# A change to a kernel

A Trainium2 kernel in Tile for eight cores. Each change is traced through the code before it is run; then its result is given, and at the end why.

## The inputs

From the reference program:

~~~python
kernel_name = 'mk_decoder_postln_d1_seqx_r4_87f8f8'
~~~

The reference program's inputs, by name, type and shape, before any split over the cores:

~~~text
x: bfloat16 [4, 512, 512]
ctx_1024: bfloat16 [4, 512, 256]
L0_attn_q_weight: bfloat16 [512, 512]
L0_attn_k_weight: bfloat16 [512, 512]
L0_attn_v_weight: bfloat16 [512, 512]
L0_attn_o_weight: bfloat16 [512, 512]
L0_attn_q_bias: bfloat16 [512]
L0_attn_k_bias: bfloat16 [512]
L0_attn_v_bias: bfloat16 [512]
L0_attn_o_bias: bfloat16 [512]
L0_xattn_Wq: bfloat16 [128, 256]
L0_xattn_bq: bfloat16 [128]
L0_xattn_Wk: bfloat16 [128, 256]
L0_xattn_bk: bfloat16 [128]
L0_ffn_w_gate: bfloat16 [2048, 512]
L0_ffn_w_up: bfloat16 [2048, 512]
L0_ffn_w_down: bfloat16 [512, 2048]
~~~

## The kernel

This version passes the check below.

~~~python
from contextlib import ExitStack
import numpy as np
import ml_dtypes
import concourse.bass as bass
import concourse.tile as tile
from concourse import mybir
F32 = mybir.dt.float32
BF = mybir.dt.bfloat16
FP = mybir.dt.float16
ALU = mybir.AluOpType
ACTF = mybir.ActivationFunctionType
AX = mybir.AxisListType
GROUPS = [list(range(8))]
MAGIC = 12582912.0
SNAP = 12.0
EIGHT = ("core_a", "core_b", "hbm")
def input_shard_spec():
    return {
        "x": (("core_a", "core_b"), None, None),
        "ctx_1024": (("core_a", "core_b"), None, None),
        "L0_attn_q_weight": (EIGHT, None),
        "L0_attn_k_weight": (EIGHT, None),
        "L0_attn_v_weight": (EIGHT, None),
        "L0_attn_o_weight": (EIGHT, None),
        "L0_ffn_w_gate": (EIGHT, None),
        "L0_ffn_w_up": (EIGHT, None),
        "L0_ffn_w_down": (None, EIGHT),
    }
def _had(n):
    h = np.ones((1, 1), np.float32)
    while h.shape[0] < n:
        h = np.block([[h, h], [h, -h]])
    return h
def kernel(tc, ins, outs):
    nc = tc.nc
    V, A, G, T, SY = nc.vector, nc.scalar, nc.gpsimd, nc.tensor, nc.sync
    out = outs[0]
    bf = ml_dtypes.bfloat16
    half = nc.sync.partition_id() % 2
    with (
        tc.sbuf_pool(name="cst", bufs=1) as cp,
        tc.sbuf_pool(name="keep", bufs=1) as kp,
        tc.sbuf_pool(name="rot", bufs=2) as rp,
        tc.psum_pool(name="psbig", bufs=2) as pbig,
        tc.psum_pool(name="psst", bufs=3) as pst,
        tc.psum_pool(name="pspv", bufs=1) as ppv,
    ):
        es = ExitStack()
        wp = es.enter_context(tc.sbuf_pool(name="work", bufs=1))
        tp = es.enter_context(tc.sbuf_pool(name="rot2", bufs=2))
        def big():
            return pbig.tile([128, 1024], F32, name="big")
        def st():
            return pst.tile([128, 512], F32, name="st")
        misc = st
        def const(arr, name, dt):
            d = nc.inline_tensor(arr, name=name + "_d")
            t = cp.tile(list(arr.shape), dt, name=name)
            SY.dma_start(out=t[:], in_=d[:])
            return t
        wnat = kp.tile([128, 2, 512], BF, name="wnat")
        for sl, lo, n in ((0, 0, "q"), (0, 64, "k"), (1, 0, "v"), (1, 64, "o")):
            A.dma_start(out=wnat[lo:lo + 64, sl, :], in_=ins[f"L0_attn_{n}_weight"][:, :])
        xn = kp.tile([128, 4, 512], BF, name="xn")
        xin = ins["x"]
        SY.dma_start(out=xn[:, 0:2, :], in_=xin[0, bass.ds(half * 256, 256), :].rearrange("(t p) c -> p t c", p=128))
        SY.dma_start(out=xn[:, 2:4, :], in_=xin[0, bass.ds((1 - half) * 256, 256), :].rearrange("(t p) c -> p t c", p=128))
        idb = const(np.eye(128, dtype=bf), "idb", BF)
        idh = const(np.eye(128, dtype=np.float16), "idh", FP)
        idf = const(np.eye(128, dtype=np.float32), "idf", F32)
        cn = wp.tile([128, 4, 256], BF, name="cn")
        A.dma_start(out=cn[:], in_=ins["ctx_1024"][0].rearrange("(t p) c -> p t c", p=128))
        xwn = wp.tile([128, 2, 256], BF, name="xwn")
        A.dma_start(out=xwn[:, 0, :], in_=ins["L0_xattn_Wq"][:, :])
        A.dma_start(out=xwn[:, 1, :], in_=ins["L0_xattn_Wk"][:, :])
        xb = wp.tile([128, 2], BF, name="xb")
        with nc.allow_non_contiguous_dma(reason="one value per partition"):
            A.dma_start(out=xb[:, 0:1], in_=ins["L0_xattn_bq"][:].rearrange("(p o) -> p o", o=1))
            A.dma_start(out=xb[:, 1:2], in_=ins["L0_xattn_bk"][:].rearrange("(p o) -> p o", o=1))
        bias_bc = wp.tile([128, 2, 512], BF, name="bias_bc")
        for i, n in enumerate("qk"):
            SY.dma_start(out=bias_bc[64 * i:64 * i + 64, 0, :], in_=ins[f"L0_attn_{n}_bias"][:].partition_broadcast(64))
        SY.dma_start(out=bias_bc[0:64, 1, :], in_=ins["L0_attn_v_bias"][:].partition_broadcast(64))
        ob_bc = kp.tile([128, 512], BF, name="ob_bc")
        SY.dma_start(out=ob_bc[:], in_=ins["L0_attn_o_bias"][:].partition_broadcast(128))
        wf = wp.tile([128, 6, 512], BF, name="wf")
        A.dma_start(out=wf[:, 0:2, :], in_=ins["L0_ffn_w_gate"].rearrange("(t p) c -> p t c", p=128))
        A.dma_start(out=wf[:, 2:4, :], in_=ins["L0_ffn_w_up"].rearrange("(t p) c -> p t c", p=128))
        A.dma_start(out=wf[:, 4:6, :].rearrange("p a (b c) -> p (a b) c", b=2), in_=ins["L0_ffn_w_down"].rearrange("(t p) c -> p t c", p=128))
        indn = np.zeros((64, 512), np.float32)
        for i in range(2):
            for c in range(8):
                indn[32 * i + c, c * 64:(c + 1) * 64] = 1
        indn = np.concatenate([indn, indn])
        ind = const(indn.astype(bf), "ind", BF)
        indf = const(np.repeat(np.eye(8, dtype=np.float32), 64, axis=1), "indf", F32)
        pln = np.zeros((8, 128), np.float32)
        mk = np.zeros((128, 5), np.float32)
        for i in range(4):
            for c in range(8):
                pln[c, 32 * i + c] = 1
        pr_ = np.arange(128)
        mk[:, 0] = -1.0 * (pr_ % 32 >= 16)
        mk[:, 1] = pr_ % 32 < 16
        mk[:, 2] = pr_ % 32 == 16
        mk[:, 3] = -1.0 * (pr_ % 64 >= 32)
        plc = const(pln, "plc", F32)
        mask = const(mk, "mask", F32)
        pwn = np.zeros((128, 14), np.float32)
        pwn[:, 0:7] = 2.0 ** -np.arange(1, 8)
        pwn[:, 7:14] = 2.0 ** np.arange(0, 7)
        pw = const(pwn, "pw", F32)
        h512 = const(_had(512).reshape(4, 128, 512).transpose(1, 0, 2).astype(bf).copy(), "h512", BF)
        ones = cp.tile([128, 128], F32, name="ones")
        V.memset(ones[:], 1.0)
        def qscale(pool, t, n, nm, P=128):
            y = pool.tile([P, n], F32, name=nm + "y")
            e = pool.tile([P, n], F32, name=nm + "e")
            s = pool.tile([P, n], F32, name=nm + "s")
            rs = pool.tile([P, n], F32, name=nm + "r")
            V.tensor_scalar(out=y[:], in0=t, scalar1=float(np.float32(1) / np.float32(7)), scalar2=None, op0=ALU.mult)
            V.scalar_tensor_tensor(out=e[:], in0=y[:], scalar=8.0, in1=t, op0=ALU.mult, op1=ALU.subtract)
            V.tensor_tensor(out=e[:], in0=e[:], in1=y[:], op=ALU.subtract)
            V.scalar_tensor_tensor(out=s[:], in0=e[:], scalar=-1.0 / 7.0, in1=y[:], op0=ALU.mult, op1=ALU.add)
            V.scalar_tensor_tensor(out=e[:], in0=s[:], scalar=8.0, in1=t, op0=ALU.mult, op1=ALU.subtract)
            V.tensor_tensor(out=e[:], in0=e[:], in1=s[:], op=ALU.subtract)
            V.scalar_tensor_tensor(out=e[:], in0=t, scalar=2.0 ** -23 / 3.5, in1=e[:], op0=ALU.mult, op1=ALU.is_lt)
            V.tensor_scalar(out=e[:], in0=e[:], scalar1=-(2.0 ** -21), scalar2=1.0, op0=ALU.mult, op1=ALU.add)
            V.tensor_scalar(out=s[:], in0=s[:], scalar1=1e-9, scalar2=None, op0=ALU.max)
            V.reciprocal(out=rs[:], in_=s[:])
            V.tensor_tensor(out=rs[:], in0=rs[:], in1=e[:], op=ALU.mult)
            return s, rs
        wt = wp.tile([128, 2], F32, name="wt")
        V.tensor_reduce(out=wt[:], in_=wnat[:], axis=AX.X, op=ALU.max, apply_absolute_value=True)
        ws, wrs = qscale(wp, wt[:], 2, "w")
        wv_ = wp.tile([128, 1024], F32, name="t4")
        wv = wv_[:].rearrange("p (a b) -> p a b", a=2)
        wq = wp.tile([128, 2, 512], BF, name="wq")
        for sl in range(2):
            V.tensor_scalar(out=wv[:, sl, :], in0=wnat[:, sl, :], scalar1=wrs[:, sl:sl + 1], scalar2=SNAP, op0=ALU.mult, op1=ALU.add)
        V.tensor_scalar(out=wv, in0=wv, scalar1=MAGIC - SNAP, scalar2=MAGIC, op0=ALU.add, op1=ALU.subtract)
        V.tensor_copy(out=wq[:, 0, :], in_=wv[:, 0, :])
        V.tensor_copy(out=wq[0:64, 1, :], in_=wv[0:64, 1, :])
        wraw = wp.tile([128, 512], BF, name="wraw")
        G.tensor_copy(out=wraw[0:64, :], in_=wnat[0:64, 1, :])
        for e in range(2):
            def perm(t):
                return t.rearrange("p (a h e d) -> p a h e d", a=4, h=4, e=2)[:, :, :, e, :]
            def nat(t):
                return t.rearrange("p (a e h d) -> p a e h d", a=4, h=4, e=2)[:, :, e, :, :]
            V.tensor_scalar(out=perm(wq[64:128, 1, :]), in0=nat(wv[64:128, 1, :]), scalar1=ws[64:128, 1:2], scalar2=None, op0=ALU.mult)
            G.tensor_copy(out=perm(wraw[64:128, :]), in_=nat(wnat[64:128, 1, :]))
        winv = wp.tile([128, 2], F32, name="winv")
        V.reciprocal(out=winv[:], in_=ws[:])
        mine0 = wp.tile([128, 4, 256], BF, name="mine0")
        mineT = wp.tile([128, 4, 4, 64], BF, name="mineT")
        mine1 = wp.tile([128, 4, 128], BF, name="mine1")
        for j, src in enumerate((wq[:, 0, :], wnat[:, 0, :], wq[:, 1, :], wraw[:])):
            pt = st()
            ptb = pt[:].bitcast(BF)
            for kt in range(4):
                T.transpose(ptb[:, kt * 128:(kt + 1) * 128], src[:, kt * 128:(kt + 1) * 128], idb[:])
            if j == 0:
                for e in range(2):
                    A.copy(out=mine0[:].rearrange("p k (h e d) -> p (k h) e d", e=2, d=16)[:, :, e, :],
                           in_=ptb[:, 0:512].rearrange("p (k d) -> p k d", d=16))
            elif j == 1:
                A.copy(out=mine1[:].rearrange("p a b -> p (a b)"), in_=ptb[:, 0:512])
            else:
                for e in range(2):
                    A.copy(out=mineT[:, 2 * (j - 2) + e], in_=ptb[:, 0:512].rearrange("p (k e d) -> p k e d", k=4, e=2)[:, :, e, :])
        dg = wp.tile([128, 2, 128], F32, name="dg")
        for sl in range(2):
            V.tensor_scalar(out=dg[:, sl, :], in0=idf[:], scalar1=winv[:, sl:sl + 1], scalar2=None, op0=ALU.mult)
        pi = misc()
        T.matmul(pi[:, 0:256], ones[:], dg[:].rearrange("p a b -> p (a b)"), start=True, stop=True)
        small = wp.tile([128, 128], F32, name="small")
        V.tensor_copy(out=small[0:64, 0:64], in_=pi[0:64, 0:64])
        V.tensor_copy(out=small[64:128, 0:64], in_=pi[64:128, 64:128])
        V.tensor_copy(out=small[:, 64:128], in_=pi[:, 128:192])
        asum = wp.tile([128, 3], F32, name="asum")
        g1 = wp.tile([128, 6, 512], BF, name="g1")
        for j in range(3):
            A.activation(g1[:, 2 * j:2 * j + 2, :].rearrange("p a b -> p (a b)"), wf[:, 2 * j:2 * j + 2, :].rearrange("p a b -> p (a b)"), ACTF.Abs, accum_out=asum[:, j:j + 1])
        W0 = wp.tile([128, 8, 4, 256], BF, name="W0")
        W1 = wp.tile([128, 8, 4, 128], BF, name="W1")
        WV = wp.tile([128, 8, 4, 64], BF, name="WV")
        WVr = wp.tile([128, 8, 4, 64], BF, name="WVr")
        WO = kp.tile([128, 8, 4, 64], BF, name="WO")
        WOr = kp.tile([128, 8, 4, 64], BF, name="WOr")
        invg = wp.tile([128, 8, 2, 64], F32, name="invg")
        asg = kp.tile([128, 8, 3], F32, name="asg")
        dests = [W0, W1, WV, WVr, WO, WOr]
        srcs = [mine0[:], mine1[:], mineT[:, 0], mineT[:, 2], mineT[:, 1], mineT[:, 3]]
        with tc.collective(replica_groups=GROUPS, shared_outs=[w[:] for w in dests] + [invg[:], asg[:]], sems=8) as cc:
            def bc(dst, src, sem):
                cc.remote_dma_broadcast_einops(dst, src, remote_sem=cc.sems[sem], repeat="R p f -> S p R f")
            order = (1, 3, 0, 6, 2, 7, 4, 5)
            for j in order:
                if j == 7:
                    bc(asg[:], asum[:], 7)
                elif j == 6:
                    bc(invg[:].rearrange("p r a b -> p r (a b)"), small[:], 6)
                else:
                    bc(dests[j][:].rearrange("p r a b -> p r (a b)"), srcs[j].rearrange("p a b -> p (a b)"), j)
            for j in order:
                cc.wait_inc(cc.sems[j], 16, acquire=[(dests + [invg, asg])[j][:]])
        def bias_tiles(n, nm, pool):
            xz_ = kp.tile([128, 2048], F32, name="k8") if nm == "x" else pool.tile([128, n * 64], F32, name=nm + "xz")
            return (pool.tile([128, n], F32, name=nm + "mx"), pool.tile([128, n], F32, name=nm + "mn"), pool.tile([128, n], F32, name=nm + "cb"),
                    xz_[:, 0:n * 64].rearrange("p (a b) -> p a b", b=64))
        def bias_part(src3, tl, lo, n):
            mx, mn, cb = (t[:, lo:lo + n] for t in tl[:3])
            V.tensor_reduce(out=mx, in_=src3, axis=AX.X, op=ALU.max)
            V.tensor_reduce(out=mn, in_=src3, axis=AX.X, op=ALU.min)
            V.tensor_tensor(out=cb, in0=mx, in1=mn, op=ALU.add)
            V.tensor_scalar(out=cb, in0=cb, scalar1=0.5, scalar2=None, op0=ALU.mult)
            V.tensor_tensor(out=mx, in0=mx, in1=cb, op=ALU.subtract)
            V.tensor_tensor(out=mn, in0=cb, in1=mn, op=ALU.subtract)
            V.tensor_tensor(out=mx, in0=mx, in1=mn, op=ALU.max)
            V.tensor_tensor(out=tl[3][:, lo:lo + n, :], in0=src3, in1=cb.unsqueeze(2).to_broadcast([128, n, 64]), op=ALU.subtract)
        def decompose(tl, nch, nm, pool, deq):
            n = 4 * nch
            mx, mn, cb, xz = tl
            cm = pool.tile([128, nch], F32, name=nm + "cm")
            V.tensor_reduce(out=cm[:], in_=mx[:].rearrange("p (a c) -> p c a", a=4), axis=AX.X, op=ALU.max)
            p1 = misc()
            T.transpose(p1[0:nch, 0:128], cm[:], idf[:])
            tm = pool.tile([nch, 1], F32, name=nm + "tm")
            V.tensor_reduce(out=tm[:], in_=p1[0:nch, 0:128], axis=AX.X, op=ALU.max)
            s1, r1 = qscale(pool, tm[:], 1, nm, P=nch)
            d3 = pool.tile([nch, 3, nch], F32, name=nm + "d3")
            for i, q in enumerate((tm, s1, r1)):
                V.tensor_scalar(out=d3[:, i, :], in0=idf[0:nch, 0:nch], scalar1=q[:, 0:1], scalar2=None, op0=ALU.mult)
            p2 = misc()
            T.matmul(p2[:, 0:3 * nch], ones[0:nch, :], d3[:].rearrange("p a b -> p (a b)"), start=True, stop=True)
            tb = pool.tile([128, 3, nch], F32, name=nm + "tb")
            V.tensor_copy(out=tb[:].rearrange("p a b -> p (a b)"), in_=p2[:, 0:3 * nch])
            thr = pool.tile([128, nch, 7], F32, name=nm + "thr")
            V.tensor_tensor(out=thr[:], in0=tb[:, 0, :].unsqueeze(2).to_broadcast([128, nch, 7]),
                            in1=pw[:, 0:7].unsqueeze(1).to_broadcast([128, nch, 7]), op=ALU.mult)
            cmp = pool.tile([128, 4, nch, 7], F32, name=nm + "cmp")
            for a in range(4):
                V.tensor_tensor(out=cmp[:, a], in0=mx[:, a * nch:(a + 1) * nch].unsqueeze(2).to_broadcast([128, nch, 7]),
                                in1=thr[:], op=ALU.is_le)
            cmpf = cmp[:].rearrange("p a c j -> p (a c) j")
            V.tensor_tensor(out=cmpf, in0=cmpf, in1=pw[:, 7:14].unsqueeze(1).to_broadcast([128, n, 7]), op=ALU.mult)
            f = pool.tile([128, 4, nch], F32, name=nm + "f")
            ff = f[:].rearrange("p a c -> p (a c)")
            V.tensor_reduce(out=ff, in_=cmpf, axis=AX.X, op=ALU.add)
            V.tensor_scalar(out=ff, in0=ff, scalar1=1.0, scalar2=None, op0=ALU.add)
            invf = pool.tile([128, 4, nch], F32, name=nm + "if")
            V.reciprocal(out=invf[:].rearrange("p a c -> p (a c)"), in_=ff)
            if deq:
                V.tensor_tensor(out=invf[:], in0=invf[:], in1=tb[:, 1, :].unsqueeze(1).to_broadcast([128, 4, nch]), op=ALU.mult)
            V.tensor_tensor(out=f[:], in0=f[:], in1=tb[:, 2, :].unsqueeze(1).to_broadcast([128, 4, nch]), op=ALU.mult)
            V.tensor_tensor(out=xz, in0=xz, in1=ff.unsqueeze(2).to_broadcast([128, n, 64]), op=ALU.mult)
            V.tensor_scalar(out=xz, in0=xz, scalar1=SNAP, scalar2=MAGIC - SNAP, op0=ALU.add, op1=ALU.add)
            r = pool.tile([128, n, 64], BF, name=nm + "q")
            V.scalar_tensor_tensor(out=r[:], in0=xz, scalar=MAGIC,
                                   in1=invf[:].rearrange("p a c -> p (a c)").unsqueeze(2).to_broadcast([128, n, 64]),
                                   op0=ALU.subtract, op1=ALU.mult)
            return r, cb, s1, r1
        pxt = big()
        pxb = pxt[:].bitcast(BF)
        for ct in range(4):
            for tt in range(4):
                T.transpose(pxb[:, ct * 512 + tt * 128: ct * 512 + tt * 128 + 128], xn[:, tt, ct * 128:(ct + 1) * 128], idb[:])
        dx = bias_tiles(32, "x", wp)
        bias_part(pxb.rearrange("p (n k) -> p n k", k=64), dx, 0, 32)
        rq, cb, xs, xrs = decompose(dx, 8, "x", wp, False)
        cbh = wp.tile([128, 2, 4, 64], BF, name="cbh")
        V.memset(cbh[:], 0.0)
        cb3 = cb[:].rearrange("p (a c) -> p a c", a=4)
        for o in (0, 32):
            V.tensor_copy(out=cbh[:, 0, :, o:o + 8], in_=cb3)
            V.tensor_tensor(out=cbh[:, 1, :, o:o + 8], in0=cb3, in1=cbh[:, 0, :, o:o + 8], op=ALU.subtract)
        psx = st()
        T.matmul(psx[:, :], xs[:].to_broadcast([8, 128]), indf[:], start=True, stop=True)
        SC = wp.tile([128, 512], F32, name="SC")
        A.copy(out=SC[:], in_=psx[:])
        psy = st()
        for tt in range(4):
            T.matmul(psy[:, tt:tt + 1], indf[:, tt * 128:(tt + 1) * 128], xs[:], start=True, stop=True, skip_group_check=True)
        T.matmul(psy[:, 8:9], plc[:], xrs[:], start=True, stop=True, skip_group_check=True)
        scK = wp.tile([128, 9], F32, name="scK")
        V.tensor_copy(out=scK[:, 0:4], in_=psy[:, 0:4])
        V.tensor_copy(out=scK[:, 8:9], in_=psy[:, 8:9])
        pcb = st()
        pcv = st()
        for dstp, w, lo in ((pcb[0:64], W1, 0), (pcb[64:128], W1, 64), (pcv[0:64], WVr, 0)):
            for j in range(8):
                hl, kt = j // 4, j % 4
                T.matmul(dstp, cbh[:, hl, kt, :], w[:, :, kt, lo:lo + 64], start=(j == 0), stop=(j == 7))
        Bf = wp.tile([128, 2, 512], F32, name="Bf")
        Bt = wp.tile([128, 2, 512], BF, name="Bt")
        Bh = wp.tile([128, 2, 512], BF, name="Bh")
        Bd = wp.tile([128, 8, 128], BF, name="Bd")
        pad_ = wp.tile([128, 1024], F32, name="t4")
        pad = pad_[:].rearrange("p (a b) -> p a b", a=8)
        for i, (pp, n) in enumerate(((pcb, 128), (pcv, 64))):
            V.tensor_tensor(out=Bf[0:n, i], in0=pp[0:n], in1=bias_bc[0:n, i], op=ALU.add)
            V.scalar_tensor_tensor(out=Bf[0:n, i].rearrange("p (a b) -> p a b", b=64), in0=Bf[0:n, i].rearrange("p (a b) -> p a b", b=64),
                                   scalar=scK[0:n, 8:9], in1=invg[0:n, :, i, :], op0=ALU.mult, op1=ALU.mult)
            V.tensor_copy(out=Bt[0:n, i], in_=Bf[0:n, i])
            V.scalar_tensor_tensor(out=Bh[0:n, i], in0=Bt[0:n, i], scalar=mask[0:n, 3:4], in1=Bf[0:n, i], op0=ALU.mult, op1=ALU.add)
        for e in range(2):
            def dup(t):
                return t.rearrange("p (n e d) -> p n e d", e=2, d=16)[:, :, e, :]
            V.tensor_copy(out=dup(Bd[:].rearrange("p g c -> p (g c)")), in_=Bh[:, 0, :].rearrange("p (n d) -> p n d", d=16))
            for p0 in (0, 64):
                for g in range(8):
                    G.tensor_copy(out=pad[p0:p0 + 1, g].rearrange("p (h e d) -> p h e d", e=2, d=16)[:, :, e], in_=invg[p0:p0 + 1, g, 0].rearrange("p (h d) -> p h d", d=16))
        svp = wp.tile([1, 4, 128], F32, name="svp")
        for e in range(2):
            for ct in range(4):
                G.tensor_copy(out=svp[:, ct].rearrange("p (h e d) -> p h e d", h=4, e=2)[:, :, e],
                              in_=invg[0:1, 2 * ct + e, 1].rearrange("p (h d) -> p h d", h=4))
        psc = st()
        for g in range(8):
            T.matmul(psc[:, g:g + 1], pad[0:1, g], ones[0:1, 0:1], start=True, stop=True, skip_group_check=True)
        for ct in range(4):
            T.matmul(psc[:, 16 + ct:17 + ct], svp[0:1, ct], ones[0:1, 0:1], start=True, stop=True, skip_group_check=True)
        psk = st()
        for g in range(8):
            T.matmul(psk[:, g:g + 1], pad[64:65, g], ones[64:65, 0:1], start=True, stop=True, skip_group_check=True)
        scl = kp.tile([128, 20], F32, name="scl")
        V.reciprocal(out=scl[:, 0:8], in_=psc[:, 0:8])
        V.reciprocal(out=scl[:, 16:20], in_=psc[:, 16:20])
        V.reciprocal(out=scl[:, 8:16], in_=psk[:, 0:8])
        V.tensor_scalar(out=scl[:, 0:8], in0=scl[:, 0:8], scalar1=0.25, scalar2=None, op0=ALU.mult)
        pct = st()
        pcb2 = pct[:].bitcast(BF)
        cT = wp.tile([128, 2, 512], BF, name="cT")
        for k in range(2):
            for tt in range(4):
                T.transpose(pcb2[:, k * 512 + tt * 128:k * 512 + (tt + 1) * 128], cn[:, tt, k * 128:(k + 1) * 128], idb[:])
        A.copy(out=cT[:].rearrange("p a b -> p (a b)"), in_=pcb2)
        pxw = st()
        pxwb = pxw[:].bitcast(BF)
        for w in range(2):
            for k in range(2):
                j = w * 2 + k
                T.transpose(pxwb[:, j * 128:(j + 1) * 128], xwn[:, w, k * 128:(k + 1) * 128], idb[:])
        xwT = wp.tile([128, 2, 2, 128], BF, name="xwT")
        A.copy(out=xwT[:].rearrange("p a b c -> p (a b c)"), in_=pxwb[:, 0:512])
        xbf = wp.tile([128, 2], F32, name="xbf")
        V.tensor_copy(out=xbf[:], in_=xb[:])
        xqk = wp.tile([128, 2, 512], FP, name="xqk")
        for w in range(2):
            pe = st()
            for k in range(2):
                T.matmul(pe[:], xwT[:, w, k, :], cT[:, k, :], start=(k == 0), stop=(k == 1))
            A.activation(xqk[:, w, :], pe[:], ACTF.Identity, bias=xbf[:, w:w + 1])
        AT = kp.tile([128, 4, 512], FP, name="AT")
        An = wp.tile([128, 4, 512], FP, name="An")
        xst = wp.tile([128, 3, 4], F32, name="xst")
        for m in range(4):
            pe = st()
            T.matmul(pe[:], xqk[:, 0, m * 128:(m + 1) * 128], xqk[:, 1, :], start=True, stop=True)
            V.tensor_reduce(out=xst[:, 0, m:m + 1], in_=pe[:], axis=AX.X, op=ALU.max, negate=True)
            A.activation(An[:, m, :], pe[:], ACTF.Exp, bias=xst[:, 0, m:m + 1], accum_out=xst[:, 1, m:m + 1])
            V.reciprocal(out=xst[:, 2, m:m + 1], in_=xst[:, 1, m:m + 1])
            V.tensor_scalar(out=An[:, m, :], in0=An[:, m, :], scalar1=xst[:, 2, m:m + 1], scalar2=None, op0=ALU.mult)
        QA = kp.tile([128, 8, 256], FP, name="QA")
        QB = kp.tile([128, 8, 256], FP, name="QB")
        KT = kp.tile([128, 8, 512], FP, name="KT")
        K2 = kp.tile([128, 8, 512], FP, name="k8")
        VH = [kp.tile([128, 4096], FP, name=f"big8{i}") for i in range(2)]
        VX = [v[:].rearrange("p (k h c) -> p k h c", k=4, h=32) for v in VH]
        for i in range(2):
            G.memset(VH[i][:], 0.0)
        rqf = rq[:].rearrange("p (a c) k -> p a (c k)", a=4)
        def v_proj(tt):
            pv = st()
            for kt in range(4):
                T.matmul(pv[:], rqf[:, kt, tt * 128:(tt + 1) * 128], WV[:, :, kt, :].rearrange("p (a e) f -> p e a f", e=2), start=(kt == 0), stop=False)
            T.matmul(pv[:], ind[0:64, tt * 128:(tt + 1) * 128], Bh[0:64, 1, :].rearrange("p (a e f) -> p e a f", e=2, f=64), start=False, stop=True)
            for e in range(2):
                src = pv[:, e * 256:(e + 1) * 256].rearrange("p (n d) -> p n d", d=16)
                dst = [VX[i][:, tt, 16 * e:16 * e + 16, 16 * e:16 * e + 16] for i in range(2)]
                A.mul(out=dst[0], in_=src, mul=scK[:, tt:tt + 1])
                V.scalar_tensor_tensor(out=dst[1], in0=src, scalar=scK[:, tt:tt + 1], in1=dst[0], op0=ALU.mult, op1=ALU.subtract)
        for g in range(8):
            pkq = big()
            for n, o, lo in ((512, 0, 128), (256, 512, 0)):
                pp = pkq[:, o:o + n]
                for j in range(4):
                    T.matmul(pp, W0[:, g, j, lo:lo + 128], rqf[:, j, 0:n], start=(j == 0), stop=False)
                p0 = lo // 2
                T.matmul(pp, Bd[p0:p0 + 64, g], ind[p0:p0 + 64, 0:n], start=False, stop=True)
            if g % 2 == 1:
                v_proj(g // 2)
            kf = tp.tile([128, 768], F32, name="kf")
            kh = tp.tile([128, 512], FP, name="kh")
            V.scalar_tensor_tensor(out=kf[:, 0:512], in0=pkq[:, 0:512], scalar=scl[:, 8 + g:9 + g], in1=SC[:], op0=ALU.mult, op1=ALU.mult)
            V.scalar_tensor_tensor(out=kf[:, 512:768], in0=pkq[:, 512:768], scalar=scl[:, g:g + 1], in1=SC[:, 0:256], op0=ALU.mult, op1=ALU.mult)
            A.copy(out=kh[:], in_=kf[:, 0:512])
            A.copy(out=QA[:, g, :], in_=kf[:, 512:768])
            A.activation(K2[:, g, :], kf[:, 0:512], ACTF.Identity, scale=mask[:, 1:2], bias=mask[:, 2:3])
            V.scalar_tensor_tensor(out=KT[:, g, :], in0=kh[:], scalar=mask[:, 0:1], in1=kf[:, 0:512], op0=ALU.mult, op1=ALU.add)
            G.tensor_tensor(out=QB[:, g, :], in0=kf[:, 512:768], in1=QA[:, g, :], op=ALU.subtract)
            G.tensor_scalar(out=QB[:, g, :], in0=QB[:, g, :], scalar1=mask[:, 1:2], scalar2=None, op0=ALU.mult)
            if g == 2:
                tot = wp.tile([128, 3], F32, name="tot")
                V.tensor_reduce(out=tot[:], in_=asg[:].rearrange("p r j -> p j r"), axis=AX.X, op=ALU.add)
                pm = misc()
                T.matmul(pm[:, 0:3], ones[:], tot[:], start=True, stop=True)
                fs = kp.tile([128, 3], F32, name="fs")
                V.tensor_scalar(out=fs[:], in0=pm[:, 0:3], scalar1=1.0 / (2048 * 512), scalar2=1e-5, op0=ALU.mult, op1=ALU.max)
                th = wp.tile([128, 2, 3], F32, name="th")
                V.tensor_scalar(out=th[:, 0, :], in0=fs[:], scalar1=0.5, scalar2=None, op0=ALU.mult)
                V.tensor_scalar(out=th[:, 1, :], in0=fs[:], scalar1=-0.5, scalar2=None, op0=ALU.mult)
                for j in range(3):
                    sl = slice(2 * j, 2 * j + 2)
                    V.tensor_scalar(out=g1[:, sl, :], in0=wf[:, sl, :], scalar1=th[:, 0, j:j + 1], scalar2=None, op0=ALU.is_gt)
                    V.scalar_tensor_tensor(out=g1[:, sl, :], in0=wf[:, sl, :], scalar=th[:, 1, j:j + 1], in1=g1[:, sl, :], op0=ALU.is_lt, op1=ALU.subtract)
                mineF = kp.tile([128, 3, 1024], BF, name="mineF")
                for j in range(3):
                    pf = st()
                    pfb = pf[:].bitcast(BF)
                    if j < 2:
                        for kt in range(4):
                            for t in range(2):
                                T.transpose(pfb[:, kt * 256 + t * 128:kt * 256 + (t + 1) * 128], g1[:, 2 * j + t, kt * 128:(kt + 1) * 128], idb[:])
                    else:
                        gd = g1[:, 4:6, :].rearrange("p a (b c) -> p (a b) c", b=2)
                        for i2 in range(2):
                            for t in range(4):
                                T.transpose(pfb[:, i2 * 512 + t * 128:i2 * 512 + (t + 1) * 128], gd[:, t, i2 * 128:(i2 + 1) * 128], idb[:])
                    A.copy(out=mineF[:, j, :], in_=pfb)
            if g == 5:
                for n in range(4):
                    pe = st()
                    peb = pe[:].bitcast(FP)
                    for m in range(4):
                        T.transpose(peb[:, m * 128:(m + 1) * 128], An[:, m, n * 128:(n + 1) * 128], idh[:])
                    A.copy(out=AT[:, n, :], in_=peb[:, 0:512])
        es.close()
        es = ExitStack()
        wp = es.enter_context(tc.sbuf_pool(name="late", bufs=1))
        tp = es.enter_context(tc.sbuf_pool(name="rot3", bufs=2))
        FT = [wp.tile([128, 8, 1024], BF, name=f"FT{j}") for j in range(3)]
        with tc.collective(replica_groups=GROUPS, shared_outs=[f[:] for f in FT], sems=3) as cc:
            for j in range(3):
                cc.remote_dma_broadcast_einops(FT[j][:], mineF[:, j, :], remote_sem=cc.sems[j], repeat="R p f -> S p R f")
            for j in range(3):
                cc.wait_inc(cc.sems[j], 16, acquire=[FT[j][:]])
        mall = [kp.tile([128, 2, 128], FP, name=f"mall{i}") for i in range(2)]
        for i in range(2):
            V.memset(mall[i][:], 0.0)
        ctxT = kp.tile([128, 4, 256], F32, name="ctxT")
        onel = cp.tile([128, 2, 32], FP, name="onel")
        V.memset(onel[:], 0.0)
        V.memset(onel[:, 0, 0:16], 1.0)
        V.memset(onel[:, 1, 16:32], 1.0)
        nhalf = cp.tile([128, 2], F32, name="nhalf")
        V.memset(nhalf[:, 0:1], -0.5)
        V.memset(nhalf[:, 1:2], -1.0)
        mTs = {}
        pvts = {}
        def s_step(g, i):
            h0, qt = 2 * (i // 2), i % 2
            tl = [st(), st()]
            for k in range(2 if g == 0 else 1):
                T.matmul(tl[k][:], idb[:], h512[:, k, :], start=True, stop=True, skip_group_check=True)
            for k in range(2):
                r = slice(32 * (h0 + k), 32 * (h0 + k) + 32)
                T.matmul(tl[k][:], QA[r, g, qt * 128:(qt + 1) * 128], KT[r, g, :], start=True, stop=True, tile_position=(32 * (h0 + k), 0))
            for k in range(2):
                V.tensor_reduce(out=mall[g % 2][:, qt, 32 * (h0 + k) + 16:32 * (h0 + k) + 17], in_=tl[k][:], axis=AX.X, op=ALU.max, negate=True)
        def m_step(g):
            pmt = misc()
            pmb = pmt[:].bitcast(FP)
            for qt in range(2):
                T.transpose(pmb[:, qt * 128:(qt + 1) * 128], mall[g % 2][:, qt, :], idh[:])
            mT = rp.tile([128, 256], FP, name="mT")
            V.tensor_tensor(out=mT[:], in0=pmb[:, 0:256], in1=QB[:, g, :], op=ALU.add)
            mTs[g] = mT
        def t_step(g, kk, pr):
            mT = mTs[g]
            ps = big()
            P = rp.tile([128, 2, 2, 256], FP, name=f"P{pr}")
            for k2 in range(2):
                kt = 2 * kk + k2
                for st_ in range(2):
                    for k in range(2):
                        h = 2 * pr + k
                        r = slice(32 * h, 32 * h + 32)
                        o = ps[:, k * 512 + k2 * 256:k * 512 + k2 * 256 + 256]
                        w, mv_ = ((KT, QA[r, g, :]), (K2, mT[r, :]))[st_]
                        T.matmul(o, w[r, g, kt * 128:(kt + 1) * 128], mv_, start=(k2 == 0 and st_ == 0), stop=(st_ == 1), tile_position=(32 * h, 0), skip_group_check=True)
            A.activation(P[:].rearrange("p a b c -> p (a b c)"), ps[:], ACTF.Exp)
            return P
        def pv_step(g, kk, Ps):
            e = g % 2
            if e == 0 and kk == 0:
                pvts[0] = ppv.tile([128, 512], F32, name="pvt")
            pvt = pvts[0]
            for k2 in range(2):
                kt = 2 * kk + k2
                first = e == 0 and kt == 0
                last = e == 1 and kt == 3
                for st_ in range(3):
                    for h in range(4):
                        w = onel[:, e, :] if st_ == 1 else VX[st_ // 2][:, kt, 16 * e + 4 * (g // 2) + h, :]
                        o = pvt[32 * h:32 * h + 32, 256 * (st_ % 2):256 * (st_ % 2) + 256]
                        T.matmul(o, w, Ps[h // 2][:, h % 2, k2, :], start=(first and st_ == 0), stop=(last and st_ > 0), tile_position=(0, 32 * h), skip_group_check=True)
            if e == 1 and kk == 1:
                ct = g // 2
                cl = rp.tile([128, 2, 256], F32, name="cl")
                A.mul(out=cl[:, 0, :], in_=pvt[:, 0:256], mul=scl[:, 16 + ct:17 + ct])
                V.reciprocal(out=cl[:, 1, :], in_=pvt[:, 256:512])
                G.tensor_tensor(out=ctxT[:, ct, :], in0=cl[:, 0, :], in1=cl[:, 1, :], op=ALU.mult)
                bias_part(ctxT[:, ct, :].rearrange("p (c k) -> p c k", k=64), dc, 4 * ct, 4)
        dc = bias_tiles(16, "c", wp)
        for i in range(4):
            s_step(0, i)
        m_step(0)
        pend = None
        for g in range(8):
            for kk in range(2):
                Ps = []
                for pr in range(2):
                    Ps.append(t_step(g, kk, pr))
                    if g < 7:
                        s_step(g + 1, kk * 2 + pr)
                if pend is not None:
                    pv_step(*pend)
                pend = (g, kk, Ps)
            if g < 7:
                m_step(g + 1)
        pv_step(*pend)
        flat = ctxT[:].rearrange("p a t -> p (a t)")
        r2, cb2, _, _ = decompose(dc, 4, "c", wp, True)
        zc = dc[3].rearrange("p a k -> p (a k)")
        r2f = r2[:].rearrange("p (a c) k -> p a (c k)", a=4)
        cb2b = wp.tile([128, 4, 4, 64], BF, name="cb2b")
        V.tensor_copy(out=cb2b[:].rearrange("p a c k -> p (a c) k"), in_=cb2[:].unsqueeze(2).to_broadcast([128, 16, 64]))
        stats = kp.tile([128, 6], F32, name="stats")
        mv = kp.tile([128, 2], F32, name="mv")
        def rstd_of(mvt, nm):
            r = rp.tile([128, 1], F32, name="rstd")
            e = rp.tile([128, 1], F32, name="vare")
            V.tensor_scalar(out=e[:], in0=mvt[:, 1:2], scalar1=1e-5, scalar2=None, op0=ALU.add)
            G.tensor_tensor(out=r[:], in0=e[:], in1=nhalf[:, 0:1], op=ALU.pow)
            return r
        def layernorm(dst, src):
            V.bn_stats(out=stats[:], in_=src)
            V.bn_aggr(out=mv[:], in_=stats[:])
            r = rstd_of(mv, "")
            V.tensor_scalar(out=dst, in0=src, scalar1=mv[:, 0:1], scalar2=r[:, 0:1], op0=ALU.subtract, op1=ALU.mult)
        xr = wp.tile([128, 2, 512], F32, name="xr")
        xo = wp.tile([128, 2, 512], F32, name="xo")
        V.tensor_tensor(out=xo[:], in0=xn[:, 0:2, :], in1=ob_bc[:].unsqueeze(1).to_broadcast([128, 2, 512]), op=ALU.add)
        TT = range(2)
        def norm_transpose(dstT, mk_src):
            rs, mvs, hs = [], [], []
            for tt in TT:
                V.tensor_tensor(out=xo[:, tt, :], in0=mk_src[:, tt * 512:(tt + 1) * 512], in1=(xo if dstT is xT else xr)[:, tt, :], op=ALU.add)
                st6 = rp.tile([128, 6], F32, name="st6")
                mv_ = rp.tile([128, 2], F32, name="mv")
                V.bn_stats(out=st6[:], in_=xo[:, tt, :])
                V.bn_aggr(out=mv_[:], in_=st6[:])
                rs.append(rstd_of(mv_, ""))
                mvs.append(mv_)
            for tt in TT:
                xh = tp.tile([128, 512], FP, name="yd")
                V.tensor_scalar(out=xh[:], in0=xo[:, tt, :], scalar1=mvs[tt][:, 0:1], scalar2=rs[tt][:, 0:1], op0=ALU.subtract, op1=ALU.mult)
                hs.append(xh)
                G.tensor_scalar(out=xr[:, tt, :], in0=xo[:, tt, :], scalar1=mvs[tt][:, 0:1], scalar2=rs[tt][:, 0:1], op0=ALU.subtract, op1=ALU.mult)
            for tt in TT:
                pt_ = st()
                ptb_ = pt_[:].bitcast(FP)
                for k in range(4):
                    T.transpose(ptb_[:, k * 128:(k + 1) * 128], hs[tt][:, k * 128:(k + 1) * 128], idh[:])
                A.copy(out=dstT[:, :, tt * 128:(tt + 1) * 128], in_=ptb_[:, 0:512].rearrange("p (a b) -> p a b", a=4))
        xT = wp.tile([128, 4, 256], FP, name="xT")
        po = big()
        for tt in TT:
            for kt in range(4):
                T.matmul(po[:, tt * 512:(tt + 1) * 512], r2f[:, kt, tt * 128:(tt + 1) * 128], WO[:, :, kt, :], start=(kt == 0), stop=False)
            for kt in range(4):
                T.matmul(po[:, tt * 512:(tt + 1) * 512], cb2b[:, kt, 2 * tt:2 * tt + 2, :].rearrange("p c k -> p (c k)"), WOr[:, :, kt, :], start=False, stop=(kt == 3))
        norm_transpose(xT, po)
        x2T = wp.tile([128, 4, 256], FP, name="x2T")
        px = big()
        for tt in TT:
            for kt in range(4):
                T.matmul(px[:, tt * 512:(tt + 1) * 512], xT[:, kt, tt * 128:(tt + 1) * 128], AT[:, kt, :], start=(kt == 0), stop=(kt == 3))
        norm_transpose(x2T, px)
        yqT = wp.tile([128, 4, 256], BF, name="yqT")
        ysc = kp.tile([128, 2, 4], F32, name="ysc")
        py = big()
        for tt in TT:
            for kt in range(4):
                T.matmul(py[:, tt * 512:(tt + 1) * 512], x2T[:, kt, tt * 128:(tt + 1) * 128], h512[:, kt, :], start=(kt == 0), stop=(kt == 3))
        for tt in TT:
            V.tensor_reduce(out=ysc[:, tt, 0:1], in_=py[:, tt * 512:(tt + 1) * 512], axis=AX.X, op=ALU.max, apply_absolute_value=True)
        V.tensor_scalar(out=ysc[:, :, 0:1], in0=ysc[:, :, 0:1], scalar1=float(512 ** -0.5), scalar2=1e-5, op0=ALU.mult, op1=ALU.max)
        V.tensor_scalar(out=ysc[:, :, 1:2], in0=ysc[:, :, 0:1], scalar1=1.0 / 127.0, scalar2=None, op0=ALU.mult)
        V.reciprocal(out=ysc[:, :, 2:3], in_=ysc[:, :, 1:2])
        V.tensor_scalar(out=ysc[:, :, 2:3], in0=ysc[:, :, 2:3], scalar1=float(512 ** -0.5), scalar2=None, op0=ALU.mult)
        for tt in TT:
            yv = tp.tile([128, 512], F32, name="yv")
            V.tensor_scalar(out=yv[:], in0=py[:, tt * 512:(tt + 1) * 512], scalar1=ysc[:, tt, 2:3], scalar2=MAGIC, op0=ALU.mult, op1=ALU.add)
            yd = tp.tile([128, 512], BF, name="yd")
            V.tensor_scalar(out=yd[:], in0=yv[:], scalar1=MAGIC, scalar2=ysc[:, tt, 1:2], op0=ALU.subtract, op1=ALU.mult)
            pyt = st()
            pytb = pyt[:].bitcast(BF)
            for k in range(4):
                T.transpose(pytb[:, k * 128:(k + 1) * 128], yd[:, k * 128:(k + 1) * 128], idb[:])
            A.copy(out=yqT[:, :, tt * 128:(tt + 1) * 128], in_=pytb[:, 0:512].rearrange("p (a b) -> p a b", a=4))
        nfs = wp.tile([128, 1], F32, name="nfs")
        V.tensor_scalar(out=nfs[:], in0=fs[:, 0:1], scalar1=-1.0, scalar2=None, op0=ALU.mult)
        hT_ = kp.tile([128, 4096], BF, name="big80")
        hT = hT_[:].rearrange("p (a b) -> p a b", a=16)
        b1_ = kp.tile([128, 4096], BF, name="big81")
        b1 = b1_[:].rearrange("p (a b) -> p a b", a=16)
        for a in range(4):
            for I in (a, a + 4, a + 8, a + 12):
                R, t = I // 2, I % 2
                pgu = st()
                for j in range(2):
                    for kt in range(4):
                        T.matmul(pgu[:, j * 256:(j + 1) * 256], FT[j][:, R, kt * 256 + t * 128:kt * 256 + (t + 1) * 128], yqT[:, kt, :], start=(kt == 0 and j == 0), stop=(kt == 3), skip_group_check=True)
                sg = tp.tile([128, 256], F32, name="sg")
                A.activation(sg[:], pgu[:, 0:256], ACTF.Silu, scale=nfs[:, 0:1])
                V.tensor_tensor(out=hT[:, I, :], in0=sg[:], in1=pgu[:, 256:512], op=ALU.mult)
            h4 = hT_[:].rearrange("p (c b a t) -> p c b a t", c=2, b=2, a=4)[:, :, :, a, :]
            m4 = b1_[:].rearrange("p (c b a t) -> p c b a t", c=2, b=2, a=4)[:, :, :, a, :]
            V.tensor_tensor(out=m4[:, :, 0], in0=h4[:, :, 0], in1=h4[:, :, 1], op=ALU.add)
            V.tensor_tensor(out=m4[:, :, 1], in0=h4[:, :, 0], in1=h4[:, :, 1], op=ALU.subtract)
            V.tensor_tensor(out=h4[:, 0], in0=m4[:, 0], in1=m4[:, 1], op=ALU.add)
            V.tensor_tensor(out=h4[:, 1], in0=m4[:, 0], in1=m4[:, 1], op=ALU.subtract)
        zT = wp.tile([128, 16, 256], BF, name="bz")
        c1536 = cp.tile([128, 2], F32, name="c1536")
        V.memset(c1536[:, 0:1], 1536.0)
        V.memset(c1536[:, 1:2], -1536.0)
        def zsub(out, in0, **_):
            A.activation(out, in0, ACTF.Identity, bias=c1536[:, 1:2])
        fo = wp.tile([128, 2, 512], BF, name="fo")
        for tt in range(2):
            if tt == 0:
                pz_ = [big(), big()]
                pz = [pz_[q // 2][:, (q % 2) * 512:(q % 2) * 512 + 512] for q in range(4)]
            else:
                pz = [st()[:], st()[:], st()[:], ppv.tile([128, 512], F32, name="pvt")[:]]
            zv = tp.tile([128, 2048], FP, name="zv")
            am = rp.tile([128, 8], F32, name="am")
            for q in range(4):
                for a in range(4):
                    T.matmul(pz[q], hT[:, 4 * q + a, tt * 128:(tt + 1) * 128], h512[:, a, :], start=(a == 0), stop=(a == 3))
            for q in range(4):
                V.tensor_reduce(out=am[:, 4 + q:5 + q], in_=pz[q], axis=AX.X, op=ALU.max, apply_absolute_value=True)
            V.tensor_reduce(out=am[:, 0:1], in_=am[:, 4:8], axis=AX.X, op=ALU.max)
            V.tensor_scalar(out=am[:, 2:3], in0=am[:, 0:1], scalar1=fs[:, 1:2], scalar2=float(2048 ** -0.5), op0=ALU.mult, op1=ALU.mult)
            V.tensor_scalar(out=am[:, 2:3], in0=am[:, 2:3], scalar1=1e-5, scalar2=1.0 / 127.0, op0=ALU.max, op1=ALU.mult)
            V.reciprocal(out=am[:, 3:4], in_=am[:, 2:3])
            V.tensor_scalar(out=am[:, 3:4], in0=am[:, 3:4], scalar1=fs[:, 1:2], scalar2=float(2048 ** -0.5), op0=ALU.mult, op1=ALU.mult)
            V.tensor_scalar(out=am[:, 2:3], in0=am[:, 2:3], scalar1=fs[:, 2:3], scalar2=None, op0=ALU.mult)
            for q in range(4):
                if q % 2 == 0:
                    V.tensor_scalar(out=zv[:, q * 512:(q + 1) * 512], in0=pz[q], scalar1=am[:, 3:4], scalar2=1536.0, op0=ALU.mult, op1=ALU.add)
                else:
                    A.activation(zv[:, q * 512:(q + 1) * 512], pz[q], ACTF.Identity, scale=am[:, 3:4], bias=c1536[:, 0:1])
            for q in range(2):
                pzt = big()
                pzb = pzt[:, 0:512].bitcast(FP)
                for k in range(8):
                    T.transpose(pzb[:, k * 128:(k + 1) * 128], zv[:, (q * 8 + k) * 128:(q * 8 + k + 1) * 128], idh[:])
                (V.tensor_scalar if q == 0 else zsub)(out=zT[:, q * 8:(q + 1) * 8, tt * 128:(tt + 1) * 128], in0=pzb.rearrange("p (a b) -> p a b", a=8), scalar1=-1536.0, scalar2=None, op0=ALU.add)
            pd_ = big()
            pd = pd_[:, 0:512]
            for I in range(16):
                T.matmul(pd, zT[:, I, tt * 128:(tt + 1) * 128], FT[2][:, I // 2, (I % 2) * 512:(I % 2) * 512 + 512], start=(I == 0), stop=(I == 15))
            V.scalar_tensor_tensor(out=xo[:, tt, :], in0=pd, scalar=am[:, 2:3], in1=xr[:, tt, :], op0=ALU.mult, op1=ALU.add)
            layernorm(fo[:, tt, :], xo[:, tt, :])
            allo = wp.tile([128, 8, 512], BF, name=f"allo{tt}")
            with tc.collective(replica_groups=GROUPS, shared_outs=[allo[:]], sems=1) as cc:
                cc.remote_dma_broadcast_einops(allo[:], fo[:, tt, :], remote_sem=cc.sems[0], repeat="R p f -> S p R f")
                cc.wait_inc(cc.sems[0], 16, acquire=[allo[:]])
            of = out[:].rearrange("b (u t p) c -> t p (b u) c", t=2, p=128)[tt]
            for q in range(4):
                (SY, A, SY, A)[q].dma_start(out=of[:, 2 * q:2 * q + 2, :], in_=allo[:, 2 * q:2 * q + 2, :])
        es.close()
~~~

## The check

Each version is built for the chip and then run in the instruction-level simulator with its race detector on. The run must end, and the outputs must be finite and agree with the reference within bounds. A version can fail by a data race, a semaphore race, a deadlock, NaN or inf, wrong values, a read of memory that it has not written, or a refusal by the build. The simulator fills memory that was never written with NaN and refuses most reads of bytes that still belong to an earlier tile. Tile gives a tile its slot at its first write; tiles of one tag take their slots in the order in which the code first writes them, while other ready work may be reordered; a deadlock over slots is found when the kernel is built. The race detector takes semaphore waits and drains, with what follows from them, as order. Queue order serves between TensorE's matmuls and transposes, except in the row-tile case below; on another engine it does not order a compute instruction's write after an earlier compute instruction's read, whatever the distance. It also counts as data races, when nothing orders them, two engines on one PSUM bank and 32-partition quadrant, reads included; two matmuls from different row tiles of one tiling mode into one bank and quadrant; and two Pool instructions in which different Q7 cores both read or both write the same 16 partitions, the cores being counted from each operand's start partition. A wait on an engine's compute instruction covers its earlier compute instructions. Most reads of SBUF or PSUM bytes last written under another tensor's name are refused, padding included.

## Change 1, to the kernel above

~~~diff
--- before.py
+++ after.py
@@ -218,7 +218,7 @@
             V.tensor_tensor(out=mx, in0=mx, in1=cb, op=ALU.subtract)
             V.tensor_tensor(out=mn, in0=cb, in1=mn, op=ALU.subtract)
             V.tensor_tensor(out=mx, in0=mx, in1=mn, op=ALU.max)
-            V.tensor_tensor(out=tl[3][:, lo:lo + n, :], in0=src3, in1=cb.unsqueeze(2).to_broadcast([128, n, 64]), op=ALU.subtract)
+            (V if n == 32 or lo == 12 else G).tensor_tensor(out=tl[3][:, lo:lo + n, :], in0=src3, in1=cb.unsqueeze(2).to_broadcast([128, n, 64]), op=ALU.subtract)
         def decompose(tl, nch, nm, pool, deq):
             n = 4 * nch
             mx, mn, cb, xz = tl
@@ -462,13 +462,22 @@
         def s_step(g, i):
             h0, qt = 2 * (i // 2), i % 2
             tl = [st(), st()]
-            for k in range(2 if g == 0 else 1):
+            for k in range(2 if g == 0 else 0):
                 T.matmul(tl[k][:], idb[:], h512[:, k, :], start=True, stop=True, skip_group_check=True)
             for k in range(2):
                 r = slice(32 * (h0 + k), 32 * (h0 + k) + 32)
                 T.matmul(tl[k][:], QA[r, g, qt * 128:(qt + 1) * 128], KT[r, g, :], start=True, stop=True, tile_position=(32 * (h0 + k), 0))
-            for k in range(2):
-                V.tensor_reduce(out=mall[g % 2][:, qt, 32 * (h0 + k) + 16:32 * (h0 + k) + 17], in_=tl[k][:], axis=AX.X, op=ALU.max, negate=True)
+            cols = [mall[g % 2][:, qt, 32 * (h0 + k) + 16:32 * (h0 + k) + 17] for k in range(2)]
+            if i % 2 == 0 or g == 0:
+                for k in range(2):
+                    V.tensor_reduce(out=cols[k], in_=tl[k][:], axis=AX.X, op=ALU.max, negate=True)
+            else:
+                sc = rp.tile([128, 2, 512], FP, name="sc")
+                for k in range(2):
+                    A.copy(out=sc[:, k, :], in_=tl[k][:])
+                for w in (256, 128, 64):
+                    V.tensor_tensor(out=sc[:, :, 0:w], in0=sc[:, :, 0:w], in1=sc[:, :, w:2 * w], op=ALU.max)
+                V.tensor_reduce(out=mall[g % 2][:, qt, 32 * h0:32 * h0 + 64].rearrange("p (k c) -> p k c", k=2)[:, :, 16], in_=sc[:, :, 0:64], axis=AX.X, op=ALU.max, negate=True)
         def m_step(g):
             pmt = misc()
             pmb = pmt[:].bitcast(FP)
@@ -552,7 +561,7 @@
             V.tensor_scalar(out=dst, in0=src, scalar1=mv[:, 0:1], scalar2=r[:, 0:1], op0=ALU.subtract, op1=ALU.mult)
         xr = wp.tile([128, 2, 512], F32, name="xr")
         xo = wp.tile([128, 2, 512], F32, name="xo")
-        V.tensor_tensor(out=xo[:], in0=xn[:, 0:2, :], in1=ob_bc[:].unsqueeze(1).to_broadcast([128, 2, 512]), op=ALU.add)
+        G.tensor_tensor(out=xo[:], in0=xn[:, 0:2, :], in1=ob_bc[:].unsqueeze(1).to_broadcast([128, 2, 512]), op=ALU.add)
         TT = range(2)
         def norm_transpose(dstT, mk_src):
             rs, mvs, hs = [], [], []
~~~

### Trace

1. The diff, in order.
 - `bias_part`: the last subtraction moves to G when n is 4 and lo is 0, 4 or 8. It touches `cxz`, `ctxT` and `ccb`.
 - `s_step`: the filler matmuls stay only for g == 0. This touches tag `st`, one bank per tile.
 - `s_step`: odd i with g > 0 takes a new path, in which A copies two banks to the new tag `sc`, three V maxima fold it, and one reduce writes two `mall` columns.
 - `xo`: the residual add moves from V to G, with `xn`, `ob_bc` and `xo` as operands.

2. `bias_part` on G. Is any operand in PSUM, which GpSimd cannot reach? The n == 32 call, whose source is `pxb`, stays on V. For n == 4 the source is `ctxT[:, ct, :]`, in SBUF; `cb` and `tl[3]` are SBUF too. `ctxT` is written just before by `G.tensor_tensor(out=ctxT[:, ct, :], ...)`. Both Pool instructions start at partition 0, so core k reads only the 16 partitions that core k wrote. `cb` comes from V and is a dependency between engines that Tile tracks. `decompose` later reads the whole of `xz` on V, behind the same tracking. The ct = 3 part (lo = 12) is written by V in a disjoint column range. No fault here.

3. Filler matmuls removed. Did they supply anything to the result? Each was `start=True, stop=True` and was followed by `T.matmul(tl[k][:], QA[...], KT[...], start=True, ...)` over the same full [128, 512] bank. The second clears the bits and overwrites all 512 columns on 128 partitions, so no bytes are lost. For g > 0 the k = 1 tile already ran without a filler.

4. Row tiles and banks. For i = 0, 1 the rows are 0 and 32; for i = 2, 3 they are 64 and 96. `tl[0]` and `tl[1]` are separate one-bank tiles. When one of the three `st` slots is taken again, the new matmul waits for the old tile's reader, and that reader waited for the old matmul. With A as reader at i = 1 and 3 the chain has the same form, so row tiles do not meet in one bank. The count of `st` tiles per step is unchanged (two, then one for `m_step`), and each has a reader that needs only `sc`.

5. The `sc` path by hand, g = 1, i = 1: h0 = 0, qt = 1. A writes sc[:, 0, 0:512] and sc[:, 1, 0:512], all 1024 elements. w = 256 folds 512 to 256, w = 128 folds to 128, w = 64 folds to 64; the reduce reads 0:64. Every read column was written under that name. In each fold the output equals `in0` exactly and is disjoint from `in1`, so no element is overwritten before its use. The V chain is V after V on the same bytes, which Tile orders.

6. The output view: `32 * h0:32 * h0 + 64` rearranged to (2, 32), column 16, gives columns 16 and 48 for h0 = 0, and 80 and 112 for h0 = 2. These match the former `cols`. The reduce gives [128, 2] from [128, 2, 64]. Shapes agree.

7. Values. Could FP16 copies change the maximum? `mall` is already FP16, rounding is monotone, and the maximum of rounded scores is the rounded maximum. No change in value.

8. `xo` on G: `xn` BF, `ob_bc` BF broadcast, `xo` F32, all in SBUF at partition 0. The later writes of `xo` come from V after tracked dependencies. Legal.

9. Space. `sc` is [128, 2, 512] FP, 2048 B, in `rp` with bufs=2, so 4096 B for as long as `rp` is open, which is the whole kernel. The Trainium skill gives 224 KiB less a 16 KiB descriptor scratch, about 208 KiB or 212992 B usable. The sums use 32 B padding.
 - `cst`: idb 256, idh 256, idf 512, ind 1024, indf 2048, plc 512, mask 32, pw 64, h512 4096, ones 512, onel 128, nhalf 32, c1536 32: 9504.
 - `keep`: wnat 2048, xn 4096, ob_bc 1024, WO and WOr 8192, k8 8192, big80 and big81 16384, AT 4096, QA and QB 8192, KT 8192, mineF 6144, mall 1024, ctxT 4096, small tiles 320: 72000.
 - `rot` before: mT 512, P0 and P1 4096, cl 2048, five small 160, twice: 13632. With `sc`: 17728.

10. First phase: `work` adds up to about 99392 (the largest are W0 16384 and W1 8192), `rot2` is 2 × (3072 + 1024) = 8192. Total 9504 + 72000 + 17728 + 107584 = 206816. This phase fits.

11. Second phase, `late`: FT 3 × 16384 = 49152, allo 2 × 8192 = 16384, bz 8192, xr and xo 8192, xT, x2T and yqT 6144, fo 2048, cxz 4096, cq 2048, cb2b 2048: 98304. The small `c` tiles and nfs add about 1248: 99552. `rot3`: 2 × (yd 1024 + yv 2048 + sg 1024 + zv 4096) = 16384. Together 115936.

12. Second-phase total before the change: 9504 + 72000 + 13632 + 115936 = 211072, which is 1920 B under 212992 and agrees with a passing build. After: 215168, which is 2176 B over. Could padding explain the excess? All the padded small tiles of the three lasting pools and `late` together hold too little slack to recover 2176 B. Could `late` shrink through sharing? Its names are distinct with bufs=1, and no removed tile gives bytes back. `sc` belongs to `rp`, which is opened outside `es`, so `es.close()` does not release it.

13. Weighing. The edits to dataflow, banks and values close. The excess of space is fixed by the shapes and met at the build, before any run. The uncertainty is the exact limit the builder uses, stated only as about 208 KiB. The forecast is that the build will find no room for the late pools beside the enlarged `rot` pool.

Verdict before the run: the build refuses it (chance of passing: 27 in 100).

### Result

The version was refused by the build.

~~~text
ValueError: Not enough space for pool "rot3" with 16 kb per partition, max_allocated=0 in MemoryType.SB. There was 13.71875 kb per partition left
Pool allocated at kernel.py:486
~~~

## Trying a fix

Steps 9 and 12 found this fault: `sc` in `rp` takes 4096 B. The message asks 16 kb for `rot3` and leaves 13.71875 kb, so 2336 B are missing. One `sc` buffer returns only 2048 B; sharing the equal-sized `yv` slots returns all 4096 B.

~~~diff
--- before.py
+++ after.py
@@ -473,5 +473,5 @@
                     V.tensor_reduce(out=cols[k], in_=tl[k][:], axis=AX.X, op=ALU.max, negate=True)
             else:
-                sc = rp.tile([128, 2, 512], FP, name="sc")
+                sc = tp.tile([128, 2, 512], FP, name="yv")
                 for k in range(2):
                     A.copy(out=sc[:, k, :], in_=tl[k][:])
~~~

Every call that reaches `sc` has g > 0 and runs after `tp` became `rot3`. Both shapes under `yv` take 2048 B, so `rot3` stays at 16384 B and `rot` returns to its old size, leaving 1760 B. `k8` already shares a slot across shapes and dtypes. Later `yv` tiles wait for the last `sc` reads and are fully written first. The remaining risk is a fault in the untested fold or Pool edits; it looks small. Chance of passing: 87 in 100.

The patched version passed the check.

The run confirms that the build now finds room and that the patched version passes the whole check; it was not run on a chip. It does not test the Pool moves, the filler removal or the fold apart. The patch cures the fault and keeps every part of the change. It gives up only separate slots for `sc` and the later `yv` tiles. The `zv` slots, 4096 B each, are large enough too.

## Why change 1 failed

The rule that decides is that all pools open together must fit one partition. The Trainium skill's page "SBUF — State Buffer" gives about 208 KiB, and the room left in the message puts the builder's limit at 212832 B. Before the change the second phase fitted with 1760 B spare, and nothing else protected it.

On a chip. The build refuses this version, so no program exists and nothing reaches a chip.

The trace in hindsight. The forecast was right. Steps 9, 11 and 12 decided it: `sc` sits in a pool that outlives `es`, and late plus rot3 come to 115936 B, as a recount confirms. Step 12 adds correctly but measures from a limit 160 B too high: against the 212832 B that the message implies, its "1920 B under 212992" is 1760 B spare and its "2176 B over" is 2336. Step 4 is false in "each has a reader that needs only `sc`": readers at even i or g == 0 write `mall`, and the reader in `m_step` takes `QB` and writes `mT`. The result settles the doubt over the builder's limit. The closed hazards of steps 2 to 8 lie in code that the patched version keeps, apart from the pool and tag of `sc`, and it passed.

To carry over. When a tile is added under a new tag to a pool that stays open for the whole kernel, multiply its padded bytes by bufs and add up every phase, the latest pools included, against about 208 KiB per partition.
